# A change to a kernel

A Trainium2 kernel in Tile for eight cores. Each change is traced through the code before it is run; then its result is given, and at the end why.

## The inputs

From the reference program:

~~~python
kernel_name = 'mk_audio_tower_d2_tok_audfeat256_r4_e47ce2'
~~~

The reference program's inputs, by name, type and shape, before any split over the cores:

~~~text
x: bfloat16 [32, 512, 128]
L0_tok_kernel: bfloat16 [3, 128, 64]
L0_tok_bias: bfloat16 [64]
L0_tok_beta: bfloat16 [64]
L0_tok_moving_mean: bfloat16 [64]
L0_tok_moving_var: bfloat16 [64]
L0_attn_Q: bfloat16 [8, 32, 64]
L0_attn_K: bfloat16 [8, 32, 64]
L0_attn_VO: bfloat16 [8, 64, 64]
L0_ffn_W1: bfloat16 [64, 256]
L0_ffn_b1: bfloat16 [256]
L0_ffn_Wg: bfloat16 [256, 8]
L0_ffn_bg: bfloat16 [8]
L0_ffn_Wd: bfloat16 [8, 256, 64]
L0_ffn_bd: bfloat16 [8, 64]
L1_attn_Wq: bfloat16 [64, 64]
L1_attn_Wk: bfloat16 [64, 64]
L1_attn_Wv: bfloat16 [64, 64]
L1_attn_Wo: bfloat16 [64, 64]
L1_ffn_router_w1: bfloat16 [64, 32]
L1_ffn_router_b1: bfloat16 [32]
L1_ffn_router_w2: bfloat16 [32, 6]
L1_ffn_router_b2: bfloat16 [6]
L1_ffn_expert_w1: bfloat16 [6, 64, 64]
L1_ffn_expert_b1: bfloat16 [6, 64]
L1_ffn_expert_w2: bfloat16 [6, 64, 64]
L1_ffn_expert_b2: bfloat16 [6, 64]
L1_ffn_expert_w3: bfloat16 [6, 64, 64]
L1_ffn_expert_b3: bfloat16 [6, 64]
~~~

## The kernel

This version passes the check below.

~~~python
import contextlib
import concourse.bass as bass
import concourse.tile as tile
from concourse import mybir
F32 = mybir.dt.float32
F16 = mybir.dt.float16
BF = mybir.dt.bfloat16
OP = mybir.AluOpType
AF = mybir.ActivationFunctionType
AX = mybir.AxisListType
NB = 4
def input_shard_spec():
    return {"x": (("core_a", "core_b", "hbm"), None, None)}
def colblk(j):
    return (j % 2) * 2 + j // 2
class K:
    def __init__(self, tc, ins, outs, pools):
        self.tc, self.nc, self.out = tc, tc.nc, outs[0]
        self.ins = {n: v[tuple(slice(None) for _ in v.shape)] for n, v in ins.items()}
        self.cp, self.wp, self.pp, self.mA, self.mB, self.vp = pools
        self.act = 0.0
        self.dve = 0.0
    def pick(self, n, half=False, bias=False):
        ca = n / 1.2 + (144 if bias else 51)
        cd = n / (1.92 if half else 0.96) + (130 if bias else 68)
        if self.act + ca < self.dve + cd:
            self.act += ca
            return True
        self.dve += cd
        return False
    def evict(self, out, in_, n, half=False):
        if self.pick(n, half):
            self.nc.scalar.copy(out=out, in_=in_)
        else:
            self.nc.vector.tensor_copy(out=out, in_=in_)
    def evict_relu(self, out, in_, n, bias):
        if self.pick(n, bias=True):
            self.nc.scalar.activation(out=out, in_=in_, func=AF.Relu, bias=bias)
        else:
            self.nc.vector.tensor_scalar(out=out, in0=in_, scalar1=bias, scalar2=0.0, op0=OP.add, op1=OP.max)
    def setup_a(self):
        nc, ins, cp, mA = self.nc, self.ins, self.cp, self.mA
        V, G, S, T = nc.vector, nc.gpsimd, nc.scalar, nc.tensor
        sy, ac = nc.sync, nc.scalar
        self.x_in = [cp.tile([128, 4, 128], BF, name=f"xin{b}") for b in range(NB)]
        kraw = cp.tile([128, 3, 64], BF, name="kraw")
        qk = cp.tile([128, 4, 64], BF, name="qkraw")
        bnr = cp.tile([128, 4, 64], BF, name="bnr")
        x = ins["x"]
        sy.dma_start(out=self.x_in[0][:], in_=x[0].rearrange("(p j) c -> p j c", j=4))
        ac.dma_start(out=kraw[:], in_=ins["L0_tok_kernel"].rearrange("k c o -> c k o"))
        for i, n in enumerate(("L0_attn_Q", "L0_attn_K")):
            (sy if i else ac).dma_start(out=qk[:, 2 * i:2 * i + 2, :], in_=ins[n].rearrange("(g h) r d -> (h r) g d", g=2))
        for i, n in enumerate(("L0_tok_bias", "L0_tok_moving_mean", "L0_tok_moving_var", "L0_tok_beta")):
            (sy if i % 2 else ac).dma_start(out=bnr[:, i, :], in_=ins[n].unsqueeze(0).to_broadcast([128, 64]))
        vo = cp.tile([128, 4, 64], BF, name="voraw")
        w1 = cp.tile([64, 256], BF, name="w1raw")
        wg = cp.tile([128, 2, 8], BF, name="wg")
        wd = cp.tile([128, 2, 8, 64], BF, name="wd")
        l1 = cp.tile([64, 4, 64], BF, name="l1raw")
        rw1 = cp.tile([64, 32], BF, name="rw1raw")
        ew1 = cp.tile([64, 6, 64], BF, name="ew1raw")
        rows = cp.tile([32, 128], BF, name="rows")
        bgr = cp.tile([128, 8], BF, name="bgr")
        bdp = cp.tile([128, 4, 64], BF, name="bdp")
        b3p = cp.tile([128, 4, 64], BF, name="b3p")
        G.memset(bdp[:], 0.0)
        G.memset(b3p[:], 0.0)
        w2 = cp.tile([128, 3, 128], BF, name="w2bd")
        w3 = cp.tile([128, 3, 128], BF, name="w3bd")
        rw2 = cp.tile([128, 8], BF, name="rw2p")
        idf = cp.tile([128, 128], F32, name="idf")
        G.memset(idf[:], 1.0)
        G.affine_select(out=idf[:], in_=idf[:], pattern=[[-1, 128]], compare_op=OP.is_equal, fill=0.0,
                        base=0, channel_multiplier=1)
        G.memset(w2[:], 0.0)
        G.memset(w3[:], 0.0)
        G.memset(rw2[:], 0.0)
        G.memset(rw2[32:33, :], -60000.0)
        G.memset(rows[:], 0.0)
        sy.dma_start(out=self.x_in[1][:], in_=x[1].rearrange("(p j) c -> p j c", j=4))
        sy.dma_start(out=vo[:], in_=ins["L0_attn_VO"].rearrange("(g h) d e -> (h d) g e", g=4))
        sy.dma_start(out=w1[:], in_=ins["L0_ffn_W1"])
        sy.dma_start(out=rows[0:2, :], in_=ins["L0_ffn_b1"].rearrange("(m p) -> m p", p=128))
        sy.dma_start(out=rows[2:5, :], in_=ins["L1_ffn_expert_b1"].rearrange("(g a) h -> g (a h)", a=2))
        sy.dma_start(out=rows[5:8, :], in_=ins["L1_ffn_expert_b2"].rearrange("(g a) h -> g (a h)", a=2))
        sy.dma_start(out=rows[8:9, 0:32], in_=ins["L1_ffn_router_b1"].unsqueeze(0))
        sy.dma_start(out=wg[:], in_=ins["L0_ffn_Wg"].rearrange("(m p) e -> p m e", p=128))
        sy.dma_start(out=bgr[:], in_=ins["L0_ffn_bg"].unsqueeze(0).to_broadcast([128, 8]))
        for j in range(4):
            sy.dma_start(out=bdp[32 * j:32 * j + 8, j, :], in_=ins["L0_ffn_bd"])
            sy.dma_start(out=b3p[32 * j:32 * j + 6, j, :], in_=ins["L1_ffn_expert_b3"])
        for m in range(2):
            sy.dma_start(out=wd[:, m], in_=ins["L0_ffn_Wd"][:, m * 128:(m + 1) * 128, :].rearrange("e p c -> p e c"))
        for i, n in enumerate(("Wq", "Wk", "Wv", "Wo")):
            sy.dma_start(out=l1[:, i, :], in_=ins["L1_attn_" + n])
        for b in range(2, NB):
            sy.dma_start(out=self.x_in[b][:], in_=x[b].rearrange("(p j) c -> p j c", j=4))
        sy.dma_start(out=rw1[:], in_=ins["L1_ffn_router_w1"])
        sy.dma_start(out=rw2[0:32, 0:6], in_=ins["L1_ffn_router_w2"])
        sy.dma_start(out=rw2[32:33, 0:6], in_=ins["L1_ffn_router_b2"].unsqueeze(0))
        sy.dma_start(out=ew1[:], in_=ins["L1_ffn_expert_w1"].rearrange("e d h -> d e h"))
        for a in range(2):
            sy.dma_start(out=w2[a * 64:(a + 1) * 64, :, a * 64:(a + 1) * 64],
                         in_=ins["L1_ffn_expert_w2"].rearrange("(g a) h f -> a h g f", a=2)[a])
            sy.dma_start(out=w3[a * 64:(a + 1) * 64, :, a * 64:(a + 1) * 64],
                         in_=ins["L1_ffn_expert_w3"].rearrange("(g a) h f -> a h g f", a=2)[a])
        idb = cp.tile([128, 128], BF, name="idb")
        idh = cp.tile([128, 128], F16, name="idh")
        V.tensor_copy(out=idb[:], in_=idf[:])
        V.tensor_copy(out=idh[:], in_=idf[:])
        cA = cp.tile([64, 128], BF, name="cA")
        cB = cp.tile([64, 128], BF, name="cB")
        V.memset(cA[:], 0.0)
        V.memset(cB[:], 0.0)
        V.tensor_scalar(out=cA[:, 0:64], in0=idf[0:64, 0:64], scalar1=-1.0 / 64, scalar2=None, op0=OP.add)
        V.tensor_copy(out=cB[:, 64:128], in_=cA[:, 0:64])
        self.mhalf = cp.tile([128, 4], F32, name="mhalf")
        G.memset(self.mhalf[:], -0.5)
        self.xh = []
        for i in range(2):
            t_ = cp.tile([128, 4, 66], F16, name=f"xh{i}")
            G.memset(t_[:, :, 64:66], 1.0)
            self.xh.append(t_)
        self.idf, self.idb, self.idh, self.cA, self.cB = idf, idb, idh, cA, cB
        kq = cp.tile([128, 3, 64], BF, name="kq")
        V.tensor_scalar(out=kq[:], in0=kraw[:], scalar1=0.0, scalar2=0.5, op0=OP.is_ge, op1=OP.subtract)
        self.kq = kq
        bnA = cp.tile([128, 64], F32, name="bnA")
        bnB = cp.tile([128, 64], F32, name="bnB")
        inv = cp.tile([128, 64], F32, name="bninv")
        V.tensor_scalar(out=inv[:], in0=bnr[:, 2, :], scalar1=1e-3, scalar2=None, op0=OP.add)
        S.activation(out=inv[:], in_=inv[:], func=AF.Sqrt)
        V.reciprocal(out=inv[:], in_=inv[:])
        V.tensor_scalar(out=bnA[:], in0=inv[:], scalar1=4.0, scalar2=None, op0=OP.mult)
        G.tensor_tensor(out=bnB[:], in0=bnr[:, 0, :], in1=bnr[:, 1, :], op=OP.subtract)
        G.tensor_tensor(out=bnB[:], in0=bnB[:], in1=inv[:], op=OP.mult)
        G.tensor_tensor(out=bnB[:], in0=bnB[:], in1=bnr[:, 3, :], op=OP.add)
        self.bnA, self.bnB = bnA, bnB
        self.off = dict(q=0, k=256, w1=512, rw1=768, ew1=896, g=1280, v=1408)
        wall = cp.tile([64, 1280], BF, name="wall")
        pt = mA.tile([64, 4, 128], BF, name="mA")
        for i in range(4):
            T.transpose(pt[:, i, :], qk[:, i, :], idb[:])
        V.tensor_copy(out=wall[:, 0:512], in_=pt[:].rearrange("p i c -> p (i c)"))
        self.wall = wall
        self.wA = cp.tile([128, 1472], F16, name="wA")
        self.wB = cp.tile([128, 1472], F16, name="wB")
        self.raw = (vo, w1, l1, rw1, ew1, rows)
        self.wg, self.wd, self.bgr, self.bdp, self.b3p = wg, wd, bgr, bdp, b3p
        self.w2, self.w3, self.rw2 = w2, w3, rw2
        for pool, wt, cm in ((self.mA, self.wA, cA), (self.mB, self.wB, cB)):
            pc = pool.tile([128, 512], F32, name="mA" if pool is self.mA else "mB")
            T.matmul(pc[:], lhsT=cm[:], rhs=wall[:, 0:512], start=True, stop=True)
            if pool is self.mA:
                V.tensor_copy(out=wt[:, 0:512], in_=pc[:])
            else:
                S.copy(out=wt[:, 0:512], in_=pc[:])
    def center(self, lo, hi, src):
        for wt, cm in ((self.wA, self.cA), (self.wB, self.cB)):
            pc = self.mB.tile([128, 512], F32, name="mB")
            self.nc.tensor.matmul(pc[:, 0:hi - lo], lhsT=cm[:], rhs=src, start=True, stop=True)
            self.evict(wt[:, lo:hi], pc[:, 0:hi - lo], hi - lo)
            yield
    def setup_b(self):
        nc, cp, mB = self.nc, self.cp, self.mB
        V, G, S, T = nc.vector, nc.gpsimd, nc.scalar, nc.tensor
        vo, w1, l1, rw1, ew1, rows = self.raw
        cA, cB, idf, idb, wall = self.cA, self.cB, self.idf, self.idb, self.wall
        self.Gp = [cp.tile([128, 4, 32], F16, name=f"Gp{i}") for i in range(2)]
        self.Gq = [cp.tile([128, 4, 32], F16, name=f"Gq{i}") for i in range(2)]
        for t_ in self.Gp + self.Gq:
            G.memset(t_[:], 0.0)
        cD = cp.tile([64, 128], BF, name="cD")
        cBD = cp.tile([128, 128], BF, name="cBD")
        G.memset(cBD[:], 0.0)
        G.tensor_copy(out=cD[:, 0:64], in_=cA[:, 0:64])
        G.tensor_copy(out=cD[:, 64:128], in_=cA[:, 0:64])
        G.tensor_copy(out=cBD[0:64, 0:64], in_=cA[:, 0:64])
        G.tensor_scalar(out=cBD[64:128, 64:128], in0=idf[64:128, 64:128], scalar1=-1.0 / 64, scalar2=None, op0=OP.add)
        yield
        vo16 = cp.tile([128, 4, 64], F16, name="vo16")
        pc = mB.tile([128, 512], F32, name="mB")
        T.matmul(pc[:, 0:256], lhsT=cBD[:], rhs=vo[:].rearrange("p g e -> p (g e)"), start=True, stop=True)
        self.evict(vo16[:].rearrange("p g e -> p (g e)"), pc[:, 0:256], 256)
        self.vo16 = vo16
        yield
        pb = mB.tile([128, 32], BF, name="mB")
        T.transpose(pb[:], rows[:], idb[0:32, 0:32])
        bcol = cp.tile([128, 9], F32, name="bcol")
        V.tensor_copy(out=bcol[:], in_=pb[:, 0:9])
        V.memset(bcol[32:33, 8:9], 1.0)
        self.bcol = bcol
        G.memset(wall[:, 768:896], 0.0)
        G.tensor_copy(out=wall[:, 512:768], in_=w1[:])
        G.tensor_copy(out=wall[:, 768:800], in_=rw1[:])
        G.tensor_copy(out=wall[:, 896:1280], in_=ew1[:].rearrange("p e h -> p (e h)"))
        yield
        yield from self.center(512, 768, wall[:, 512:768])
        r4i = cp.tile([128, 4], mybir.dt.int32, name="r4i")
        r4 = cp.tile([128, 4], F32, name="r4")
        G.iota(r4i[:], pattern=[[1, 4]], base=0, channel_multiplier=4)
        G.tensor_copy(out=r4[:], in_=r4i[:])
        G.tensor_scalar(out=r4[:], in0=r4[:], scalar1=1.0, scalar2=None, op0=OP.max)
        V.reciprocal(out=r4[:], in_=r4[:])
        rcp = mB.tile([128, 2, 256], F32, name="mB")
        rcr = cp.tile([128, 4, 128], F32, name="rcr")
        G.tensor_copy(out=rcr[:], in_=r4[:].unsqueeze(2).to_broadcast([128, 4, 128]))
        yield
        for j in range(4):
            T.matmul(rcp[:, j % 2, j // 2::2], lhsT=rcr[:, j, :], rhs=idf[:], start=True, stop=True)
        rc = cp.tile([128, 2, 256], F32, name="rc")
        self.evict(rc[:], rcp[:], 512)
        yield
        self.mask = []
        for hu in range(2):
            m0 = cp.tile([128, 2, 256], F32, name=f"mask{hu}0")
            G.affine_select(out=m0[:], in_=rc[:], pattern=[[1, 2], [2, 256]], compare_op=OP.is_ge, fill=0.0,
                            base=-hu, channel_multiplier=-2)
            m1 = cp.tile([128, 2, 128], F32, name=f"mask{hu}1")
            G.affine_select(out=m1[:], in_=rc[:, :, 128:256], pattern=[[1, 2], [2, 128]], compare_op=OP.is_ge, fill=0.0,
                            base=-hu, channel_multiplier=-2)
            self.mask.append((m0, m1))
            yield
        yield from self.center(768, 1280, wall[:, 768:1280])
        gt = cp.tile([64, 64], F16, name="gt")
        pg = mB.tile([64, 64], F32, name="mB")
        T.matmul(pg[:], lhsT=l1[:, 1, :], rhs=l1[:, 0, :], start=True, stop=True)
        self.evict(gt[:], pg[:], 64)
        yield
        wot = cp.tile([64, 64], BF, name="wot")
        pw = mB.tile([64, 64], BF, name="mB")
        T.transpose(pw[:], l1[:, 3, :], idb[0:64, 0:64])
        self.evict(wot[:], pw[:], 64)
        yield
        wh = cp.tile([64, 192], F16, name="wh")
        pg2 = mB.tile([64, 192], F32, name="mB")
        T.matmul(pg2[:, 0:128], lhsT=gt[:], rhs=cD[:], start=True, stop=True)
        T.matmul(pg2[:, 128:192], lhsT=l1[:, 2, :], rhs=wot[:], start=True, stop=True)
        self.evict(wh[:], pg2[:], 192)
        yield
        yield from self.center(1280, 1472, wh[:])
        vbd = cp.tile([128, 2, 64], F16, name="vbd")
        G.tensor_copy(out=vbd[:, 0, :], in_=self.wA[:, 1408:1472])
        G.tensor_copy(out=vbd[:, 1, :], in_=self.wB[:, 1408:1472])
        self.vbd = vbd
        self.A1 = []
        for i in range(2):
            row = []
            for hu in range(2):
                t_ = cp.tile([128, 2, 256], F16, name=f"A1_{i}{hu}")
                G.memset(t_[:, :, 0:128], 0.0)
                row.append(t_)
            self.A1.append(row)
        yield
    def ln(self, h, pool, tag, xh=None):
        nc, wp = self.nc, self.wp
        V, G, T = nc.vector, nc.gpsimd, nc.tensor
        st = wp.tile([128, 4, 6], F32, name="lnst" + tag)
        mv = wp.tile([128, 4, 2], F32, name="lnmv" + tag)
        for s in range(4):
            V.bn_stats(out=st[:, s, :], in_=h[:, s, :])
        for s in range(4):
            V.bn_aggr(out=mv[:, s, :], in_=st[:, s, :])
        self.dve += 840
        yield
        r = wp.tile([128, 4], F32, name="lnr" + tag)
        G.tensor_scalar(out=r[:], in0=mv[:, :, 1], scalar1=1e-5, scalar2=None, op0=OP.add)
        G.tensor_tensor(out=r[:], in0=r[:], in1=self.mhalf[:], op=OP.pow)
        xs = wp.tile([128, 4, 64], F16, name="xh2" + tag)
        G.tensor_tensor(out=xs[:], in0=h[:], in1=r[:].unsqueeze(2).to_broadcast([128, 4, 64]), op=OP.mult)
        if xh is not None:
            G.tensor_copy(out=xh[:, :, 0:64], in_=xs[:])
        yield
        px = self.pt([128, 2, 128], F16) if pool is None else pool.tile([128, 2, 128], F16, name="mA")
        for i in range(2):
            T.transpose(px[:, i, :], xs[:, 2 * i:2 * i + 2, :].rearrange("p a c -> p (a c)"), self.idh[:])
        return px
    def proj(self, out, w_lo, n, xT):
        T = self.nc.tensor
        T.matmul(out[:, 0:256], lhsT=self.wA[:, w_lo:w_lo + n], rhs=xT, start=True, stop=True)
        T.matmul(out[:, 256:512], lhsT=self.wB[:, w_lo:w_lo + n], rhs=xT, start=True, stop=True)
    def pre(self, b, st):
        nc, wp, mA = self.nc, self.wp, self.mA
        V, G, S, T = nc.vector, nc.gpsimd, nc.scalar, nc.tensor
        aT = wp.tile([128, 516], BF, name="aT")
        G.memset(aT[:, 512:516], 0.5)
        px = mA.tile([128, 4, 128], BF, name="mA")
        for j in range(4):
            T.transpose(px[:, j, :], self.x_in[b][:, j, :], self.idb[:])
        V.tensor_scalar(out=aT[:, 0:512].rearrange("c (p j) -> c j p", j=4), in0=px[:], scalar1=0.0, scalar2=0.5,
                        op0=OP.is_ge, op1=OP.subtract)
        self.dve += 600
        yield
        pc = mA.tile([128, 4, 64], F32, name="mA")
        for j in range(4):
            for k in range(3):
                T.matmul(pc[:, j, :], lhsT=aT[:, j + k:j + k + 509:4], rhs=self.kq[:, k, :], start=(k == 0), stop=(k == 2))
        h = wp.tile([128, 4, 64], F32, name="h0")
        V.tensor_tensor(out=h[:], in0=pc[:], in1=self.bnA[:].unsqueeze(1).to_broadcast([128, 4, 64]), op=OP.mult)
        G.tensor_tensor(out=h[:], in0=h[:], in1=self.bnB[:].unsqueeze(1).to_broadcast([128, 4, 64]), op=OP.add)
        self.dve += 335
        yield
        px = yield from self.ln(h, mA, "a", self.xh[b % 2])
        xT = wp.tile([128, 256], F16, name="xTa")
        self.evict(xT[:], px[:].rearrange("c i p -> c (i p)"), 256, True)
        yield
        qk = {}
        for g in (0, 2, 1, 3):
            pq = mA.tile([128, 512], F32, name="mA")
            self.proj(pq, g * 128, 128, xT[:])
            t_ = wp.tile([128, 512], F16, name=f"qk{g}")
            self.evict(t_[:], pq[:], 512)
            qk[g] = t_
            yield
        st.update(h=h, xh=self.xh[b % 2], qk=qk)
    def scores(self, st, g, th, s, P, sc, par):
        nc = self.nc
        qk = st["qk"]
        c = colblk(s) * 128
        for hh in range(4):
            r = 32 * hh
            nc.tensor.matmul(sc[:, hh, par, :], lhsT=qk[2 + g][r:r + 32, c:c + 128],
                             rhs=qk[g][r:r + 32, th * 256:(th + 1) * 256], start=True, stop=True)
        nc.scalar.activation(out=P[:, s], in_=sc[:, :, par, :], func=AF.Exp, scale=0.125)
        self.act += 904
    def group_end(self, st, g, th, P):
        nc, wp = self.nc, self.wp
        V, G, S, T = nc.vector, nc.gpsimd, nc.scalar, nc.tensor
        xh = st["xh"]
        if g == 0 and th == 0:
            st["cT"] = wp.tile([128, 2, 2, 2, 2, 128], F16, name="ctxT")
        cn = wp.tile([128, 2, 4, 64], F16, name="cn")
        for i in range(2):
            pv = self.vp.tile([128, 4, 65], F32, name="pv")
            for hh in range(4):
                for s in range(4):
                    kk = 127 if s >= 2 else 128
                    T.matmul(pv[:, hh, :], lhsT=P[0:kk, s, hh, i * 128:(i + 1) * 128], rhs=xh[0:kk, s, 0:65],
                             start=(s == 0), stop=(s == 3))
                if hh == 1:
                    yield
            rs = wp.tile([128, 4], F32, name="rs")
            V.reciprocal(out=rs[:], in_=pv[:, :, 64])
            V.tensor_tensor(out=cn[:, i], in0=pv[:, :, 0:64], in1=rs[:].unsqueeze(2).to_broadcast([128, 4, 64]),
                            op=OP.mult)
            self.dve += 335 + 100
            yield
        pt = self.mA.tile([128, 2, 2, 128], F16, name="mA")
        for i in range(2):
            for pr in range(2):
                T.transpose(pt[:, i, pr, :], cn[:, i, 2 * pr:2 * pr + 2].rearrange("p a c -> p (a c)"), self.idh[:])
        self.evict(st["cT"][:, g, th], pt[:], 512, True)
    def attn_out(self, st):
        nc, wp = self.nc, self.wp
        po = self.mA.tile([128, 4, 64], F32, name="mA")
        for j in range(4):
            for pr in range(4):
                nc.tensor.matmul(po[:, j, :], lhsT=st["cT"][:, pr // 2, j % 2, j // 2, pr % 2, :], rhs=self.vo16[:, pr, :],
                                 start=(pr == 0), stop=(pr == 3))
        h2 = wp.tile([128, 4, 64], F32, name="h1")
        nc.vector.tensor_tensor(out=h2[:], in0=po[:], in1=st["h"][:], op=OP.add)
        self.dve += 335
        st["h"] = h2
    def pt(self, shape, dt):
        return self.post_pool.tile(shape, dt, name=self.post_tag)
    def gateT(self, Gt):
        pg = self.pt([128, 128], F16)
        self.nc.tensor.transpose(pg[:], Gt[:].rearrange("p j e -> p (j e)"), self.idh[:])
        gT = self.wp.tile([128, 128], F16, name="gT")
        self.evict(gT[:], pg[:], 128, True)
        yield
        return gT
    def ffn0(self, b, st):
        nc, wp = self.nc, self.wp
        V, G, S, T = nc.vector, nc.gpsimd, nc.scalar, nc.tensor
        h = st["h"]
        px = yield from self.ln(h, None, "b")
        xT = wp.tile([128, 256], F16, name="xTb")
        self.evict(xT[:], px[:].rearrange("c i p -> c (i p)"), 256, True)
        yield
        H = wp.tile([128, 2, 512], F16, name="H")
        for m in range(2):
            pq = self.pt([128, 512], F32)
            self.proj(pq, self.off["w1"] + m * 128, 128, xT[:])
            S.activation(out=H[:, m, :], in_=pq[:], func=AF.Gelu, bias=self.bcol[:, m:m + 1])
            self.act += 571
            if m == 1:
                self.act += 2566
            yield
        pl = self.pt([128, 4, 8], F32)
        for j in range(4):
            c = colblk(j) * 128
            for m in range(2):
                T.matmul(pl[:, j, :], lhsT=H[:, m, c:c + 128], rhs=self.wg[:, m, :], start=(m == 0), stop=(m == 1))
        L = wp.tile([128, 4, 8], F32, name="L0")
        V.tensor_tensor(out=L[:], in0=pl[:], in1=self.bgr[:].unsqueeze(1).to_broadcast([128, 4, 8]), op=OP.add)
        mx = wp.tile([128, 4], F32, name="mx0")
        V.tensor_reduce(out=mx[:], in_=L[:], axis=AX.X, op=OP.max)
        V.tensor_tensor(out=L[:], in0=L[:], in1=mx[:].unsqueeze(2).to_broadcast([128, 4, 8]), op=OP.subtract)
        E = wp.tile([128, 4, 8], F32, name="E0")
        S.activation(out=E[:], in_=L[:], func=AF.Exp)
        self.act += 120
        yield
        Z = wp.tile([128, 4], F32, name="Z0")
        V.tensor_reduce(out=Z[:], in_=E[:], axis=AX.X, op=OP.add)
        V.reciprocal(out=Z[:], in_=Z[:])
        Gt = self.Gp[b % 2]
        Gm = wp.tile([128, 4, 8], F32, name="G0")
        G.tensor_scalar(out=Gm[:], in0=L[:], scalar1=0.0, scalar2=None, op0=OP.is_ge)
        G.tensor_tensor(out=Gt[:, :, 0:8], in0=Gm[:], in1=Z[:].unsqueeze(2).to_broadcast([128, 4, 8]), op=OP.mult)
        self.dve += 500
        yield
        gy = wp.tile([128, 4, 512], F16, name="gy")
        for j in range(4):
            c = colblk(j) * 128
            py = self.pt([128, 512], F32)
            for m in range(2):
                T.matmul(py[:], lhsT=H[:, m, c:c + 128], rhs=self.wd[:, m].rearrange("p e c -> p (e c)"),
                         start=(m == 0), stop=(m == 1))
            V.tensor_tensor(out=gy[:, j].rearrange("p (e c) -> p e c", c=64), in0=py[:].rearrange("p (e c) -> p e c", c=64),
                            in1=Gt[:, j, 0:8].unsqueeze(2).to_broadcast([128, 8, 64]), op=OP.mult)
            self.dve += 600
            yield
        gT = yield from self.gateT(Gt)
        po = self.pt([128, 4, 64], F32)
        T.matmul(po[:], lhsT=gT[:], rhs=self.bdp[:], start=True, stop=False, skip_group_check=True)
        for j in range(4):
            for e in range(8):
                T.matmul(po[:, j, :], lhsT=self.idh[:], rhs=gy[:, j, e * 64:(e + 1) * 64], start=False,
                         stop=(j == 3 and e == 7), skip_group_check=True)
        h2 = wp.tile([128, 4, 64], F32, name="h2")
        V.tensor_tensor(out=h2[:], in0=po[:], in1=h[:], op=OP.add)
        self.dve += 335
        st["h"] = h2
        yield
    def attn1(self, b, st):
        nc, wp = self.nc, self.wp
        V, G, S, T = nc.vector, nc.gpsimd, nc.scalar, nc.tensor
        h = st["h"]
        px = yield from self.ln(h, None, "b")
        xN = wp.tile([128, 256], F16, name="xN")
        self.evict(xN[:].rearrange("c (p i) -> c i p", i=2), px[:], 256, True)
        yield
        pq = self.pt([128, 512], F32)
        self.proj(pq, self.off["g"], 128, xN[:])
        qd = wp.tile([128, 512], F16, name="qd")
        self.evict(qd[:], pq[:], 512)
        yield
        pvv = self.pt([128, 2, 128], F32)
        for k in range(2):
            T.matmul(pvv[:, k, :], lhsT=xN[:, k * 128:(k + 1) * 128], rhs=self.vbd[:].rearrange("p a c -> p (a c)"),
                     start=True, stop=True)
        v = wp.tile([128, 2, 2, 64], F16, name="v1")
        self.evict(v[:].rearrange("p k a c -> p k (a c)"), pvv[:], 256)
        yield
        A0 = []
        A1 = self.A1[b % 2]
        for hu in range(2):
            r = hu * 64
            a0 = wp.tile([128, 2, 256], F16, name=f"A0_{hu}")
            pl = self.pt([128, 512], F32)
            T.matmul(pl[:], lhsT=xN[r:r + 64, 0:128], rhs=qd[r:r + 64, :], start=True, stop=True)
            V.scalar_tensor_tensor(out=a0[:].rearrange("p a b -> p (a b)"), in0=pl[:], scalar=0.0,
                                   in1=self.mask[hu][0][:].rearrange("p a b -> p (a b)"), op0=OP.max, op1=OP.mult)
            self.dve += 600
            A0.append(a0)
            yield
            pl2 = self.pt([128, 2, 128], F32)
            T.matmul(pl2[:], lhsT=xN[r:r + 64, 128:256], rhs=qd[r:r + 64, :].rearrange("c (a b) -> c a b", a=2)[:, :, 128:256],
                     start=True, stop=True)
            V.scalar_tensor_tensor(out=A1[hu][:, :, 128:256], in0=pl2[:], scalar=0.0,
                                   in1=self.mask[hu][1][:], op0=OP.max, op1=OP.mult)
            self.dve += 335
            yield
        po = self.pt([128, 4, 64], F32)
        for j in range(4):
            f, i = j % 2, j // 2
            n = 0
            for hu in range(2):
                for k in range(2):
                    A = A0[hu] if k == 0 else A1[hu]
                    T.matmul(po[:, j, :], lhsT=A[:, f, i::2], rhs=v[:, k, hu, :], start=(n == 0), stop=(n == 3))
                    n += 1
        h2 = wp.tile([128, 4, 64], F32, name="h3")
        V.tensor_tensor(out=h2[:], in0=po[:], in1=h[:], op=OP.add)
        self.dve += 335
        st["h"] = h2
        yield
    def ffn1(self, b, st, out):
        nc, wp = self.nc, self.wp
        V, G, S, T = nc.vector, nc.gpsimd, nc.scalar, nc.tensor
        h = st["h"]
        px = yield from self.ln(h, None, "b")
        xT = wp.tile([128, 256], F16, name="xTb")
        self.evict(xT[:], px[:].rearrange("c i p -> c (i p)"), 256, True)
        yield
        rh = wp.tile([128, 512], F16, name="rh")
        pq = self.pt([128, 512], F32)
        self.proj(pq, self.off["rw1"], 128, xT[:])
        self.evict_relu(rh[:], pq[:], 512, self.bcol[:, 8:9])
        yield
        pl = self.pt([128, 4, 8], F32)
        for j in range(4):
            c = colblk(j) * 128
            T.matmul(pl[:, j, :], lhsT=rh[:, c:c + 128], rhs=self.rw2[:], start=True, stop=True)
        m8 = wp.tile([128, 4, 8], F32, name="m8")
        for s in range(4):
            V.max(out=m8[:, s, :], in_=pl[:, s, :])
        D = wp.tile([128, 4, 8], F32, name="D1")
        V.tensor_tensor(out=D[:], in0=pl[:], in1=m8[:, :, 0:1].to_broadcast([128, 4, 8]), op=OP.subtract)
        self.dve += 400
        yield
        d2 = wp.tile([128, 4], F32, name="d2")
        G.tensor_tensor(out=d2[:], in0=m8[:, :, 1], in1=m8[:, :, 0], op=OP.subtract)
        E = wp.tile([128, 4, 8], F32, name="E1")
        S.activation(out=E[:], in_=D[:], func=AF.Exp)
        e2 = wp.tile([128, 4], F32, name="e2")
        S.activation(out=e2[:], in_=d2[:], func=AF.Exp)
        self.act += 220
        yield
        h1 = wp.tile([128, 3, 512], BF, name="h1x")
        h2 = wp.tile([128, 3, 512], BF, name="h2x")
        for g in range(3):
            pq = self.pt([128, 512], F32)
            self.proj(pq, self.off["ew1"] + g * 128, 128, xT[:])
            self.evict_relu(h1[:, g], pq[:], 512, self.bcol[:, 2 + g:3 + g])
            yield
        Z = wp.tile([128, 4], F32, name="Z1")
        V.tensor_reduce(out=Z[:], in_=E[:], axis=AX.X, op=OP.add)
        V.reciprocal(out=Z[:], in_=Z[:])
        dp = wp.tile([128, 4], F32, name="dp")
        G.tensor_scalar(out=dp[:], in0=e2[:], scalar1=-1.0, scalar2=1.0, op0=OP.mult, op1=OP.add)
        G.tensor_tensor(out=dp[:], in0=dp[:], in1=Z[:], op=OP.mult)
        wdt = wp.tile([128, 4], F32, name="wdt")
        S.activation(out=wdt[:], in_=dp[:], func=AF.Tanh, scale=0.5)
        self.dve += 200
        self.act += 100
        yield
        w2 = wp.tile([128, 4], F32, name="w2t")
        G.tensor_scalar(out=w2[:], in0=wdt[:], scalar1=-0.5, scalar2=0.5, op0=OP.mult, op1=OP.add)
        Ga = wp.tile([128, 4, 8], F32, name="Ga")
        Gb = wp.tile([128, 4, 8], F32, name="Gb")
        G.tensor_scalar(out=Ga[:], in0=D[:], scalar1=0.0, scalar2=None, op0=OP.is_ge)
        G.tensor_tensor(out=Ga[:], in0=Ga[:], in1=wdt[:].unsqueeze(2).to_broadcast([128, 4, 8]), op=OP.mult)
        V.tensor_tensor(out=Gb[:], in0=D[:], in1=d2[:].unsqueeze(2).to_broadcast([128, 4, 8]), op=OP.is_ge)
        G.tensor_tensor(out=Gb[:], in0=Gb[:], in1=w2[:].unsqueeze(2).to_broadcast([128, 4, 8]), op=OP.mult)
        G.tensor_tensor(out=self.Gq[b % 2][:, :, 0:8], in0=Ga[:], in1=Gb[:], op=OP.add)
        self.dve += 100
        yield
        for g in range(3):
            pq = self.pt([128, 512], F32)
            T.matmul(pq[:], lhsT=self.w2[:, g, :], rhs=h1[:, g, :], start=True, stop=True)
            self.evict_relu(h2[:, g], pq[:], 512, self.bcol[:, 5 + g:6 + g])
            yield
        gy = wp.tile([128, 4, 384], BF, name="gy2")
        for j in range(4):
            c = colblk(j) * 128
            py = self.pt([128, 384], F32)
            for g in range(3):
                T.matmul(py[:, g * 128:(g + 1) * 128], lhsT=h2[:, g, c:c + 128], rhs=self.w3[:, g, :],
                         start=True, stop=True)
            V.tensor_tensor(out=gy[:, j].rearrange("p (e c) -> p e c", c=64), in0=py[:].rearrange("p (e c) -> p e c", c=64),
                            in1=self.Gq[b % 2][:, j, 0:6].unsqueeze(2).to_broadcast([128, 6, 64]), op=OP.mult)
            self.dve += 465
            yield
        gT = yield from self.gateT(self.Gq[b % 2])
        po = self.pt([128, 4, 64], F32)
        T.matmul(po[:], lhsT=gT[:], rhs=self.b3p[:], start=True, stop=False, skip_group_check=True)
        for j in range(4):
            for e in range(6):
                T.matmul(po[:, j, :], lhsT=self.idb[:], rhs=gy[:, j, e * 64:(e + 1) * 64], start=False,
                         stop=(j == 3 and e == 5), skip_group_check=True)
        V.tensor_tensor(out=out, in0=po[:], in1=h[:], op=OP.add)
        self.dve += 335
        yield
    def post(self, b, st, mine, done):
        yield from self.ffn0(b, st)
        yield from self.attn1(b, st)
        yield from self.ffn1(b, st, mine[:])
        done(b)
def kernel(tc, ins, outs):
    nc = tc.nc
    with (
        tc.sbuf_pool(name="const", bufs=1) as cp,
        tc.sbuf_pool(name="work", bufs=2) as wp,
        tc.sbuf_pool(name="pbuf", bufs=3) as pp,
        tc.psum_pool(name="mAp", bufs=1) as mA,
        tc.psum_pool(name="mBp", bufs=2) as mB,
        contextlib.ExitStack() as es,
    ):
        every = [cp.tile([128, 8, 256], BF, name=f"every{b}") for b in range(NB)]
        mine = [cp.tile([128, 4, 64], BF, name=f"mine{b}") for b in range(NB)]
        with tc.collective(replica_groups=[list(range(8))], shared_outs=[e[:] for e in every], sems=NB) as cc:
            sp = es.enter_context(tc.psum_pool(name="scp", bufs=1))
            vp = es.enter_context(tc.psum_pool(name="pvp", bufs=1))
            k = K(tc, ins, outs, (cp, wp, pp, mA, mB, vp))
            k.post_pool, k.post_tag = mB, "mB"
            sc = sp.tile([128, 4, 2, 256], F32, name="sc")
            out = outs[0][:, :, :].rearrange("(r b) t c -> b r t c", b=NB)
            def done(b):
                cc.remote_dma_broadcast_einops(every[b][:], mine[b][:].rearrange("p j c -> p (j c)"),
                                               remote_sem=cc.sems[b], repeat="R p f -> S p R f")
            def store(b):
                cc.wait_inc(cc.sems[b], 16, acquire=[every[b][:]])
                nc.sync.dma_start(out=out[b][:, 0:508, :].rearrange("r (p j) c -> p r (j c)", j=4), in_=every[b][0:127])
                nc.scalar.dma_start(out=out[b][:, 508:510, :].rearrange("r j c -> r (j c)").unsqueeze(0),
                                    in_=every[b][127:128, :, 0:128])
            def run(g, n=10 ** 9):
                for _ in range(n):
                    try:
                        next(g)
                    except StopIteration:
                        return False
                return True
            k.setup_a()
            st = [dict() for _ in range(NB)]
            run(k.pre(0, st[0]))
            side = [k.setup_b()]
            pend = None
            par = 0
            for b in range(NB):
                nxt = k.pre(b + 1, st[b + 1]) if b + 1 < NB else None
                for g in range(2):
                    for th in range(2):
                        P = pp.tile([128, 4, 4, 256], BF, name="P")
                        for s in range(4):
                            k.scores(st[b], g, th, s, P, sc, par)
                            par ^= 1
                            if pend is not None:
                                if not run(pend[0], 1):
                                    if pend[1] is not None:
                                        pend[1]()
                                    pend = None
                            if nxt is not None and (g, th, s) >= (0, 0, 3):
                                run(nxt, 1)
                            for _ in range(2):
                                while side and not run(side[0], 1):
                                    side.pop(0)
                        if pend is not None:
                            run(pend[0])
                            if pend[1] is not None:
                                pend[1]()
                            pend = None
                        fin = None
                        if g == 1 and th == 1:
                            def fin(b=b):
                                k.attn_out(st[b])
                                side.append(k.post(b, st[b], mine[b], done))
                        pend = (k.group_end(st[b], g, th, P), fin)
                if nxt is not None:
                    run(nxt)
            run(pend[0])
            pend[1]()
            k.act = k.dve = max(k.act, k.dve)
            es.close()
            with tc.psum_pool(name="late", bufs=5, reuse_waits="tile") as late:
                k.post_pool, k.post_tag = late, "lt"
                while side:
                    for g in list(side):
                        if not run(g, 1):
                            side.remove(g)
            for b in range(NB):
                store(b)
~~~

## The check

Each version is built for the chip and then run in the instruction-level simulator with its race detector on. The run must end, and the outputs must be finite and agree with the reference within bounds. A version can fail by a data race, a semaphore race, a deadlock, NaN or inf, wrong values, a read of memory that it has not written, or a refusal by the build. The simulator fills memory that was never written with NaN and refuses most reads of bytes that still belong to an earlier tile. Tile gives a tile its slot at its first write; tiles of one tag take their slots in the order in which the code first writes them, while other ready work may be reordered; a deadlock over slots is found when the kernel is built. The race detector takes semaphore waits and drains, with what follows from them, as order. Queue order serves between TensorE's matmuls and transposes, except in the row-tile case below; on another engine it does not order a compute instruction's write after an earlier compute instruction's read, whatever the distance. It also counts as data races, when nothing orders them, two engines on one PSUM bank and 32-partition quadrant, reads included; two matmuls from different row tiles of one tiling mode into one bank and quadrant; and two Pool instructions in which different Q7 cores both read or both write the same 16 partitions, the cores being counted from each operand's start partition. A wait on an engine's compute instruction covers its earlier compute instructions. Most reads of SBUF or PSUM bytes last written under another tensor's name are refused, padding included.

## Change 1, to the kernel above

~~~diff
--- before.py
+++ after.py
@@ -18,6 +18,7 @@
         self.tc, self.nc, self.out = tc, tc.nc, outs[0]
         self.ins = {n: v[tuple(slice(None) for _ in v.shape)] for n, v in ins.items()}
         self.cp, self.wp, self.pp, self.mA, self.mB, self.vp = pools
+        self.exps = []
         self.act = 0.0
         self.dve = 0.0
     def pick(self, n, half=False, bias=False):
@@ -320,9 +321,13 @@
         c = colblk(s) * 128
         for hh in range(4):
             r = 32 * hh
-            nc.tensor.matmul(sc[:, hh, par, :], lhsT=qk[2 + g][r:r + 32, c:c + 128],
-                             rhs=qk[g][r:r + 32, th * 256:(th + 1) * 256], start=True, stop=True)
-        nc.scalar.activation(out=P[:, s], in_=sc[:, :, par, :], func=AF.Exp, scale=0.125)
+            mm = nc.tensor.matmul(sc[:, hh, par, :], lhsT=qk[2 + g][r:r + 32, c:c + 128],
+                                  rhs=qk[g][r:r + 32, th * 256:(th + 1) * 256], start=True, stop=True)
+            if len(self.exps) > 1:
+                self.tc.declare_no_dep(mm.ins, self.exps[-1].ins, reason="disjoint halves of the score banks")
+                self.tc.add_manual_dep(mm.ins, self.exps[-2].ins.name, mybir.DependencyInfo(
+                    mybir.DependencyClass.Sync, mybir.DependencyReason.DATA), reason="same half of the score banks")
+        self.exps.append(nc.scalar.activation(out=P[:, s], in_=sc[:, :, par, :], func=AF.Exp, scale=0.125))
         self.act += 904
     def group_end(self, st, g, th, P):
         nc, wp = self.nc, self.wp
~~~

### Trace

1. The diff by hunk.
- `__init__` gains `self.exps = []`, a Python list. It touches no buffer.
- `scores` keeps each matmul handle `mm`. Once two exps exist, it declares no dependency between `mm` and `self.exps[-1]`, and adds a Sync edge between `mm` and `self.exps[-2]`. The places touched are `sc` in PSUM and the order between TensorE and ScalarE.
- The Exp's handle is appended to `self.exps`. Operands, shapes, tags and pools stay the same.

2. Layout of `sc`. `sc = sp.tile([128, 4, 2, 256], F32, name="sc")` is 4·2·256·4 = 8192 bytes per partition, which is four 2 KiB banks. One `hh` takes 2·256·4 = 2048 bytes, exactly one bank. `par` therefore selects columns 0-255 or 256-511 of the same bank. The tile is written as one tensor for the whole run, in a pool with `bufs=1`.

3. Accesses of one call. The four matmuls write `sc[:, hh, par, :]`, with hh 0..3 in banks 0..3, all 128 output partitions, hence all four quadrants. The Exp reads `sc[:, :, par, :]`, half of each of those four banks in all quadrants. Each call thus touches all four banks, whatever `par` is.

4. First trips. Call 0 (par 0) and call 1 (par 1) have `len(self.exps)` 0 and 1, so the condition is false and tracked dependencies stay: call 1's matmuls wait for exp 0. Call 2 (par 0) has exps 0 and 1. It is freed from exp 1 and tied to exp 0. Call 2 writes columns 0-255 of banks 0-3, while exp 1 reads columns 256-511 of banks 0-3.

5. Are the bytes safe? Exp n-1 reads the other half, and the earlier reader of the written half is exp n-2, covered by the Sync edge. With `par ^= 1` on each call, exps[-2] always has the same par as call n. At the byte level the edges suffice.

6. Does the disjointness of bytes settle it? The Trainium skill's PSUM page states that two different engines on one bank and 32-partition quadrant collide even at disjoint columns, TensorE write against ScalarE read among them, and that the hardware does not arbitrate. The check counts this as a data race. The stated reason, "disjoint halves of the score banks", concerns columns and not banks.

7. Could another wait order call n's matmuls after exp n-1? The Sync edge names exp n-2, which precedes exp n-1 on ScalarE, so it does not cover exp n-1. Exp n-1 waits for call n-1's matmuls, which is the other direction. TensorE's own queue says nothing about ScalarE's completion.

8. Do intervening TensorE instructions bring a later ScalarE wait? After call 1, `side` runs two steps of `setup_b`: the transpose of `rows` with `V.tensor_copy(out=bcol[:]...`, then the first `center` matmul. Its `mB` slot was freed by the eviction of the vo16 product, traced after call 0 and before exp 1, on whichever engine `pick` chose. Its operand comes from Pool writes to `wall`. Neither requires exp 1.

9. A middle trip: b = 1, g = 0, th = 1, s = 1. Between s = 0 and s = 1, `group_end` steps run PV matmuls that read the previous group's `P`; that needs exps up to the previous s = 3, not the new s = 0. `pre` and `post` steps sometimes evict on ScalarE after exp n-1, and a later TensorE instruction waiting on that would cover it by the engine's order. `pick` makes this occasional, and many evictions go to VectorE. Nothing covers every one of the 64 calls. The last call, b = 3, g = 1, th = 1, s = 3, has the same pair.

10. Row tiles: rows `r = 32 * hh` go to bank hh, one row tile per bank in every call, so no two row tiles meet in one `sc` bank. That place is clean.

11. Deadlock and operands: each added edge points from a later matmul to an earlier Exp, so it forms no cycle, and no operand changed. How the builder treats `declare_no_dep` internally is not printed; its plain meaning is that the tracked edge is dropped.

12. Weighing. The unordered pair is call n's matmul write and exp n-1's read in banks 0-3, first at call 2. Values would be right by bytes, so no numeric fault is expected ahead of it. The forecast is a data race by PSUM bank conflict.

Verdict before the run: it fails with a data race (chance of passing: 6 in 100).

### Result

The version failed with a data race.

~~~text
concourse.bass_interp.WorkerRaceCondition: Worker process crashed during simulation: 1 (exit code 1), 2 (exit code 1), 3 (exit code 1), 4 (exit code 1), 5 (exit code 1), 6 (exit code 1), 7 (exit code 1), 8 (exit code 1)
Worker 1 raised bass_rust.PsumBankConflict: PSUM bank conflict (core 0): Activation READ(sc_126) and the earlier PE WRITE(sc_126) both use PSUM bank 3, partitions 0-31, and nothing orders them: the earlier instruction is PE instruction #100 and engine Activation is only synchronized with PE instructions through #98. Two engines may not access one 2048-byte PSUM bank within the same 32-partition quadrant at the same time, reads included and whether or not their bytes overlap (here partitions 0-127 on PE and 0-127 on Activation): the bank is one single-ported RAM per partition and the hardware d [cut]
Prior Instruction I-349 :  PE Matmult out=[dt.float32@sc_126_set:[[2048, 128], [1, 256]]] in=[dt.float16@qk0_290_set:[[512, 32], [1, 256]], dt.float16@qk2_295_set+128:[[512, 32], [1, 128]]] start_tensor_calc=True stop_tensor_calc=True tile_size=(32, 128) tile_position=(0, 0) ldweights=False  layer=timed_kernel
Current Instruction I-336 : ACT Activation wait:S[PE_88]>=51 out=[dt.bfloat16@P_307_set+1024:[[4096, 128], [1, 1024]]] in=[dt.float32@sc_126_set+256:[[2048, 128], [512, 4], [1, 256]], 0, 0.125, 0] func=ActivationFunctionType.Exp  update:S[Activation_88]++1 layer=timed_kernel
Prior Instruction Traceback:
File "kernel.py", line 633, in kernel
k.scores(st[b], g, th, s, P, sc, par)
File "kernel.py", line 324, in scores
mm = nc.tensor.matmul
~~~

## Trying a fix

Step 12 found it, at call 2: I-349 writes `sc_126` from offset 0 (par 0) while I-336, call 1's Exp, reads from +256, both in PSUM bank 3. `par` must select whole banks, yet each bank must keep its one row tile: pair two heads with two `s` values.

~~~diff
--- before.py
+++ after.py
@@ -319,14 +319,17 @@
         nc = self.nc
         qk = st["qk"]
-        c = colblk(s) * 128
-        for hh in range(4):
+        m = s // 2 * 2
+        for i in range(4):
+            hh, t = 2 * par + i // 2, i % 2
             r = 32 * hh
-            mm = nc.tensor.matmul(sc[:, hh, par, :], lhsT=qk[2 + g][r:r + 32, c:c + 128],
+            c = colblk(m + t) * 128
+            mm = nc.tensor.matmul(sc[:, hh, t, :], lhsT=qk[2 + g][r:r + 32, c:c + 128],
                                   rhs=qk[g][r:r + 32, th * 256:(th + 1) * 256], start=True, stop=True)
             if len(self.exps) > 1:
-                self.tc.declare_no_dep(mm.ins, self.exps[-1].ins, reason="disjoint halves of the score banks")
+                self.tc.declare_no_dep(mm.ins, self.exps[-1].ins, reason="disjoint pairs of score banks")
                 self.tc.add_manual_dep(mm.ins, self.exps[-2].ins.name, mybir.DependencyInfo(
-                    mybir.DependencyClass.Sync, mybir.DependencyReason.DATA), reason="same half of the score banks")
-        self.exps.append(nc.scalar.activation(out=P[:, s], in_=sc[:, :, par, :], func=AF.Exp, scale=0.125))
+                    mybir.DependencyClass.Sync, mybir.DependencyReason.DATA), reason="same pair of score banks")
+        self.exps.append(nc.scalar.activation(out=P[:, 2 * par:2 * par + 2, m:m + 2, :],
+                                              in_=sc[:, 2 * par:2 * par + 2, :, :], func=AF.Exp, scale=0.125))
         self.act += 904
     def group_end(self, st, g, th, P):
@@ -342,5 +345,5 @@
                 for s in range(4):
                     kk = 127 if s >= 2 else 128
-                    T.matmul(pv[:, hh, :], lhsT=P[0:kk, s, hh, i * 128:(i + 1) * 128], rhs=xh[0:kk, s, 0:65],
+                    T.matmul(pv[:, hh, :], lhsT=P[0:kk, hh, s, i * 128:(i + 1) * 128], rhs=xh[0:kk, s, 0:65],
                              start=(s == 0), stop=(s == 3))
                 if hh == 1:
~~~

Consecutive calls use disjoint bank pairs of `sc`; `exps[-2]` read the pair being rewritten. Bank `hh` still meets only row tile `32 * hh`. Each group has four calls, so `par` equals `s % 2`, and the calls fill all 16 blocks of `P`, now head-major, before `group_end` reads it. PSUM stays at eight banks. The remaining risk is an indexing slip or a conflict that the first message hid; both look small. Chance of passing: 90 in 100.

The patched version passed the check.

The run confirms that pairing heads with `s` values keeps consecutive calls in different banks, and the pass covers the head-major `P`; the patched version was not run on a chip. The patch cures the fault and, by the code, still leaves one call's matmuls free to overlap the Exp before it. By the code, `declare_no_dep` and the manual Sync edge now look redundant; no run tested it without them.

## Why change 1 failed

The rule that decides the case is the one in the Trainium skill's PSUM page and in the check: two engines may not access one bank and 32-partition quadrant at the same time, even at disjoint columns, so something must order them. In the passing kernel Tile's own same-bank ordering protected these lines.

A chip can be harmed too: the page reports `PSUM_COLLISION` and mostly wrong data for colliding reads. That chip outcome is not run here.

The trace in hindsight. The forecast was right. Step 6 decided it, setting banks against the column argument in the reason string; steps 4 and 12 named the very pair that the run reported.

Recounted: `sc` is 8192 bytes per partition, four banks; of the 64 calls, 62 receive the new edges.

Step 11 rested on the plain meaning of `declare_no_dep`; the failing run bears out that no such edge protected the pair. Step 9's remark that `pick` covers a pair only now and then stays untested, since the run stopped at call 2 and the patched version no longer needs such cover.

Step 10's one row tile per bank holds, and the patched version keeps it while `par` comes to select pairs of banks.

To carry over. When a change drops a dependency in PSUM because two accesses use disjoint columns, compute which 2 KiB banks and quadrants each engine touches; halves that two engines may use at the same time must differ in bank or quadrant, not only in columns. When the split moves to whole banks, check also that no bank and quadrant gathers matmuls from two row tiles with nothing but queue order between them.
